# A change to a kernel

A Trainium2 kernel in Tile for eight cores. Each change is traced through the code before it is run; then its result is given, and at the end why.

## The inputs

From the reference program:

~~~python
kernel_name = 'mk_decoder_preln_d1_seqx_r4_0ad0e3'
~~~

The reference program's inputs, by name, type and shape, before any split over the cores:

~~~text
x: bfloat16 [8, 512, 256]
ctx_512: bfloat16 [8, 512, 128]
L0_attn_W_qkv: bfloat16 [768, 256]
L0_attn_b_qkv: bfloat16 [768]
L0_attn_W_out: bfloat16 [256, 256]
L0_attn_b_out: bfloat16 [256]
L0_xattn_Wk: bfloat16 [256, 256]
L0_xattn_bk: bfloat16 [256]
L0_xattn_Wq: bfloat16 [256, 256]
L0_xattn_bq: bfloat16 [256]
L0_xattn_Wv: bfloat16 [256, 256]
L0_xattn_bv: bfloat16 [256]
L0_xattn_Wck: bfloat16 [128, 256]
L0_xattn_bck: bfloat16 [256]
L0_xattn_Wcq: bfloat16 [256, 256]
L0_xattn_bcq: bfloat16 [256]
L0_xattn_Wcv: bfloat16 [128, 256]
L0_xattn_bcv: bfloat16 [256]
L0_xattn_Wp: bfloat16 [256, 256]
L0_xattn_bp: bfloat16 [256]
L0_ffn_Wg: bfloat16 [256, 16]
L0_ffn_w1: bfloat16 [16, 256, 1024]
L0_ffn_w2: bfloat16 [16, 1024, 256]
~~~

## The kernel

This version passes the check below. Parts that the changes do not touch are left out, as marked.

~~~python
import numpy as np
import ml_dtypes
import concourse.bass as bass
import concourse.tile as tile
from concourse import mybir
from concourse.libnrt import PhysicalAddress, get_dma_mask_from_physical, logical_to_physical_core_id
F32 = mybir.dt.float32
F16 = mybir.dt.float16
BF = mybir.dt.bfloat16
I32 = mybir.dt.int32
ALU = mybir.AluOpType
ACTF = mybir.ActivationFunctionType
AX = mybir.AxisListType
PSUM = bass.MemoryType.PSUM
NH = 16
BLK = 64
NOV = 7
NSLOT = NH * BLK + NOV * BLK
NPAIR = 12
CAP = 256
NRES = 13
LO, HI = 1e-30, 1e30
def input_shard_spec():
    ax = ("core_a", "core_b", "hbm")
    return {"x": (ax, None, None), "ctx_512": (ax, None, None)}
def _constants():
    p = np.arange(128)
    rot = np.zeros((128, 256), np.float32)
    for h in range(8):
        for j in range(16):
            rot[h * 16 + j, h * 32 + j] = 1.0
        for i in range(8):
            rot[h * 16 + 2 * i + 1, h * 32 + 16 + 2 * i] = -1.0
            rot[h * 16 + 2 * i, h * 32 + 16 + 2 * i + 1] = 1.0
    dup = np.zeros((128, 128), np.float32)
    for r in range(4):
        for j in range(16):
            for a in (0, 16):
                for b in (0, 16):
                    dup[r * 32 + a + j, r * 32 + b + j] = 1.0
    ident = np.eye(128, dtype=np.float32)
    upper = (p[:, None] < p[None, :]).astype(np.float32)
    ones = np.ones((128, 128), np.float32)
    theta = (1.0 / np.float32(10000.0) ** (np.arange(8, dtype=np.float32) / 8)).astype(np.float32)
    fr = np.arange(512, dtype=np.float32)[:, None] * theta[None, :]
    cs = np.zeros((128, 512), np.float32)
    for r in range(4):
        for j in range(16):
            cs[r * 32 + j] = np.cos(fr[:, j // 2])
            cs[r * 32 + 16 + j] = np.sin(fr[:, j // 2])
    b16a = np.concatenate([ident, rot], 1).astype(ml_dtypes.bfloat16)
    b16b = np.concatenate([upper, ones], 1).astype(ml_dtypes.bfloat16)
    h16 = np.concatenate([ident, dup], 1).astype(np.float16)
    mask4 = (p[:, None] // 32 == np.arange(16)[None, :] % 4).astype(np.float32)
    par = (p[:, None] // 16 % 2 == np.arange(2)[None, :]).astype(np.float32)
    mask8 = (p[:, None] // 16 == np.arange(16)[None, :] % 8).astype(np.float32)
    pidx = p[:, None] + 128.0 * np.arange(NPAIR)[None, :] + 1.0
    e64 = np.broadcast_to(np.arange(16) * float(BLK) + 1.0, (128, 16))
    eidx = np.broadcast_to(np.arange(16) + 100.0, (128, 16))
    thr = np.broadcast_to(np.arange(1, 4) * float(BLK), (128, 3))
    kk = np.broadcast_to(np.arange(NOV) * 1.0, (128, NOV))
    one16 = np.ones((128, 16))
    parts = (("ident", ident), ("pidx", pidx), ("e64", e64), ("eidx", eidx), ("thr", thr), ("kk", kk), ("one16", one16), ("ones", ones), ("mask8", mask8), ("mask4", mask4), ("par", par))
    f32 = np.concatenate([a for _, a in parts], 1).astype(np.float32)
    offs = {}
    o = 0
    for n, a in parts:
        offs[n] = (o, o + a.shape[1])
        o += a.shape[1]
    lower = (np.arange(8)[None, :] < np.arange(8)[:, None]).astype(np.float32)
    return b16a, b16b, h16, cs, np.ascontiguousarray(f32), offs, lower
def kernel(tc, ins, outs):
    nc = tc.nc
    out = outs[0]
    V, S, G, T = nc.vector, nc.scalar, nc.gpsimd, nc.tensor
# ... lines 76 to 81 left out
    d_low = nc.inline_tensor(lower_np, name="cst_low")
    pid = nc.sync.partition_id()
    W = lambda n: ins["L0_attn_" + n]
    X = lambda n: ins["L0_xattn_" + n]
    w1d, w2d, wgd = ins["L0_ffn_w1"], ins["L0_ffn_w2"], ins["L0_ffn_Wg"]
    import contextlib
    from collections import deque
    es = contextlib.ExitStack()
    with es:
        pool = lambda name, bufs=1, **k: es.enter_context(tc.tile_pool(name=name, bufs=bufs, **k))
        per = pool("per")
        wp = pool("ffnw")
        x2 = per.tile([128, 4, 256], F32, name="x2")
        xn3 = per.tile([128, 4, 256], F16, name="xn3")
        ohb = per.tile([128, 4, 16], BF, name="ohb")
        gate = per.tile([128, 4], F32, name="gate")
        lg3 = per.tile([128, 16], F32, name="lg3")
        st3 = per.tile([128, 4], F32, name="st3")
        lall = per.tile([128, 12, 16], F32, name="lall")
        cf = per.tile([128, f32_np.shape[1]], F32, name="cf")
        cba = per.tile([128, 384], BF, name="cba")
        cbb = per.tile([128, 256], BF, name="cbb")
        iota_h = per.tile([128, NSLOT], F16, name="iota_h")
        ch = per.tile([128, h16_np.shape[1]], F16, name="ch")
        low = per.tile([1, 8], F32, name="low")
        mhalf = per.tile([128, 4], F32, name="mhalf")
        cfs = lambda n: cf[:, fo[n][0]:fo[n][1]]
        ident_b, rot_b, upper_b, ones_b = cba[:, 0:128], cba[:, 128:384], cbb[:, 0:128], cbb[:, 128:256]
        ident_h, dup_h = ch[:, 0:128], ch[:, 128:256]
        w1s = wp.tile([128, NRES, 2, 1024], BF, name="w1s")
        w2s = wp.tile([128, NRES, 8, 256], BF, name="w2s")
        def attention_phase():
            at = contextlib.ExitStack()
            with at:
                ap_ = at.enter_context(tc.tile_pool(name="att", bufs=1))
                wk = at.enter_context(tc.tile_pool(name="wk", bufs=2))
                pp = at.enter_context(tc.tile_pool(name="pp", bufs=6))
                psS = at.enter_context(tc.tile_pool(name="psS", bufs=2, space=PSUM))
                psA = at.enter_context(tc.tile_pool(name="psA", bufs=2, space=PSUM))
                psM = at.enter_context(tc.tile_pool(name="psM", bufs=2, space=PSUM))
                _phase(ap_, wk, pp, psS, psA, psM)
        def _phase(ap_, wk, pp, psS, psA, psM):
            ET = mybir.EngineType
# ... lines 125 to 128 left out
            def mm_ps(shape, dt=F32):
                return psM.tile(shape, dt, name="mm", tag="mm")
            x_bf = ap_.tile([128, 4, 256], BF, name="x_bf", tag="sx")
            nc.sync.dma_start(out=x_bf[:], in_=ins["x"][0].rearrange("(t p) d -> p t d", p=128))
            nc.sync.dma_start(out=cba[:], in_=d_b16a[:, :])
            wqkv = ap_.tile([128, 6, 256], BF, name="wqkv", tag="sh3")
            nc.scalar.dma_start(out=wqkv[:], in_=W("W_qkv")[:, :].rearrange("(r p) d -> p r d", p=128))
            cs = ap_.tile([128, 512], F32, name="cs", tag="cs")
            nc.scalar.dma_start(out=cs[:], in_=d_cs[:, :])
            nc.sync.dma_start(out=ch[:], in_=d_h16[:, :])
            bv6 = ap_.tile([6, 128], BF, name="bv6", tag="bv6")
            nc.sync.dma_start(out=bv6[:], in_=W("b_qkv")[:].rearrange("(r p) -> r p", p=128))
            bias_bc = ap_.tile([128, 5, 256], BF, name="bias_bc")
            for i, ap in enumerate((W("b_qkv")[512:768], W("b_out")[:])):
                nc.sync.dma_start(out=bias_bc[:, i, :], in_=ap.partition_broadcast(128))
            wout = ap_.tile([128, 2, 256], BF, name="wout", tag="wout")
            nc.sync.dma_start(out=wout[:], in_=W("W_out")[:, :].rearrange("(r p) d -> p r d", p=128))
            ctx_bf = ap_.tile([128, 4, 128], BF, name="ctx_bf", tag="ctx_bf")
            nc.sync.dma_start(out=ctx_bf[:], in_=ins["ctx_512"][0].rearrange("(t p) d -> p t d", p=128))
            bv8 = ap_.tile([8, 128], BF, name="bv8")
# ... lines 149 to 151 left out
            for n in ("Wck", "Wcv", "Wcq", "Wk", "Wq", "Wv", "Wp"):
                k = 1 if n in ("Wck", "Wcv") else 2
                xw[n] = ap_.tile([128, k, 256], BF, name="x" + n)
# ... lines 155 to 159 left out
            wg_b = ap_.tile([128, 2, 16], BF, name="wg_b")
# ... lines 161 to 167 left out
            def ln_stats(src, mv):
                st = wk.tile([128, 6], F32, name="st")
                V.bn_stats(st[:], src)
                V.bn_aggr(mv, st[:])
            def ln_rstd(var, n):
                rs = wk.tile([128, n], F32, name="rs%d" % n)
                G.tensor_scalar_add(rs[:], var, 1e-5)
                rinst[0] = G.tensor_tensor(rs[:], rs[:], mhalf[:, 0:n], op=ALU.pow)
                return rs
            def evac(eng, dst, src):
                if eng is S:
                    S.copy(dst, src)
                else:
                    V.tensor_copy(dst, src)
            def transpose_to(dst, src, ident, dt, eng):
                ps = mm_ps([128, 2, 128], dt)
                for kt in range(2):
                    T.transpose(ps[:, kt, :], src[:, kt * 128:(kt + 1) * 128], ident)
                evac(eng, dst, ps[:])
            qbds = [ap_.tile([128, 16, 128], F16, name="qbd%d" % i) for i in range(3)]
            kT1 = ap_.tile([128, 4, 512], F16, name="kT1")
            qT1 = ap_.tile([128, 4, 512], F16, name="qT1")
            V1 = ap_.tile([128, 4, 16, 17], F16, name="V1")
            wqkT = ap_.tile([128, 2, 2, 512], F16, name="wqkT", tag="sh4a")
            xvT = ap_.tile([128, 2, 768], F16, name="xvT", tag="sh4b")
            xnT = xvT[:, :, 0:512]
            wvT = xvT[:, :, 512:768]
            woT = ap_.tile([128, 2, 256], F16, name="woT")
            x1 = ap_.tile([128, 4, 256], F32, name="x1")
# ... lines 197 to 200 left out
            def warm(n, cols=512):
                for _ in range(n):
                    T.matmul(dps[:, 0:cols], lhsT=qbds[1][:, 0, :], rhs=qbds[1][:, 1:1 + cols // 128, :], start=True, stop=True)
            dps = psA.tile([128, 512], F32, name="av", tag="av")
# ... lines 205 to 207 left out
            mv4 = ap_.tile([128, 4, 2], F32, name="mv4")
            rs4 = []
            for h in range(2):
                sts = [wk.tile([128, 6], F32, name="st") for _ in range(2)]
# ... lines 212 to 215 left out
                rs = wk.tile([128, 2], F32, name="rs2")
# ... lines 217 to 221 left out
            pst = psA.tile([128, 4, 2, 128], F16, name="av", tag="av")
            def xnorm(t):
                V.tensor_scalar(xns[:, t, :], x_bf[:, t, :], mv4[:, t, 0:1], rs4[t // 2][:, t % 2:t % 2 + 1], op0=ALU.subtract, op1=ALU.mult)
            wps = [psS.tile([128, 2, 2, 256], F32, name="s", tag="s") for _ in range(2)]
            def wrot(which, r):
                for kt in range(2):
                    T.matmul(wps[which][:, r, kt], lhsT=wqkv[:, 2 * which + r, kt * 128:(kt + 1) * 128], rhs=rot_b, start=True, stop=True)
            def wevac(eng, which, r):
                evac(eng, wqkT[:, which, :, r * 256:(r + 1) * 256], wps[which][:, r])
            def xnt(h, eng):
                for t in (2 * h, 2 * h + 1):
                    for kt in range(2):
                        T.transpose(pst[:, t, kt, :], xns[:, t, kt * 128:(kt + 1) * 128], ident_h)
                evac(eng, xnT[:, :, h * 256:(h + 1) * 256].rearrange("p k (t q) -> p k t q", t=2), pst[:, 2 * h:2 * h + 2].rearrange("p t k q -> p k t q"))
# ... lines 236 to 243 left out
            bcol = ap_.tile([128, 6], BF, name="bcol")
# ... lines 245 to 252 left out
            bext = ap_.tile([128, 2, 4], F32, name="bext")
            S.copy(bext[:], bext_ps[:])
            xnt(1, V)
            G.memset(qbds[2][:], 0.0)
            def wtrans(dst, src, base, eng):
                ps = mm_ps([128, 2, 256], BF)
                for kt in range(2):
                    for r in range(2):
                        T.transpose(ps[:, kt, r * 128:(r + 1) * 128], src[:, base + r, kt * 128:(kt + 1) * 128], ident_b)
                evac(eng, dst, ps[:])
            qas = {}
            def projq(g, c0, c1):
                ps = mm_ps([128, c1 - c0])
                for kt in range(2):
                    T.matmul(ps[:], lhsT=wqkT[:, 0, kt, g * 128:(g + 1) * 128], rhs=xnT[:, kt, c0:c1], start=kt == 0, stop=kt == 1)
                qas[g] = wk.tile([128, 512], F16, name="qa")
                V.scalar_tensor_tensor(qas[g][:, c0:c1], ps[:], bext[:, 0, g:g + 1], cs[:, c0:c1], op0=ALU.add, op1=ALU.mult)
            def projk(g):
                ps = mm_ps([128, 512])
                for kt in range(2):
                    T.matmul(ps[:], lhsT=wqkT[:, 1, kt, g * 128:(g + 1) * 128], rhs=xnT[:, kt, :], start=kt == 0, stop=kt == 1)
                V.scalar_tensor_tensor(kT1[:, g, :], ps[:], bext[:, 1, g:g + 1], cs[:], op0=ALU.add, op1=ALU.mult)
            def dupq(g, c0, c1):
                ps = mm_ps([128, c1 - c0])
                T.matmul(ps[:], lhsT=dup_h, rhs=qas[g][:, c0:c1], start=True, stop=True)
                S.copy(qT1[:, g, c0:c1], ps[:])
            def projv1(t):
                ps = mm_ps([128, 256])
                for kt in range(2):
                    T.matmul(ps[:], lhsT=xnT[:, kt, t * 128:(t + 1) * 128], rhs=wvT[:, kt, :], start=kt == 0, stop=kt == 1)
                V.tensor_tensor(V1[:, t, :, 0:16], hv(ps[:]), bview(0), op=ALU.add)
            def build1(t, buf, g=None, G_=None):
                b4 = buf[:].rearrange("p (G r a) q -> p G r a q", r=4, a=2)
                for r in range(4):
                    rows = slice(32 * r, 32 * r + 32)
                    if g is not None:
                        V.tensor_copy(b4[rows, g // 2, r, g % 2, :], qT1[rows, g, t * 128:(t + 1) * 128])
                    elif G_ is not None:
                        V.tensor_copy(b4[rows, G_, r, :, :], qT1[rows, 2 * G_:2 * G_ + 2, t * 128:(t + 1) * 128])
                    else:
                        V.tensor_copy(b4[rows, :, r, :, :], qT1[rows, :, t * 128:(t + 1) * 128].rearrange("p (G a) q -> p G a q", a=2))
            def build2(qT, t, buf):
                b4 = buf[:].rearrange("p (G r a) q -> p G r a q", r=4, a=2)
                for r in range(4):
                    rows = slice(32 * r, 32 * r + 32)
                    V.tensor_copy(b4[rows, :, r, :, :], qT[rows, :, :, t * 128:(t + 1) * 128])
# ... lines 299 to 301 left out
            def step(ent):
                try:
                    d = next(ent[0])
                    ent[1] = clock[0] + (1 if d is None else d)
                except StopIteration:
                    bg.remove(ent)
            def add_bg(gen, delay=1, key=None):
                bg.append([gen, clock[0] + delay, key])
            def pump():
                clock[0] += 1
                for ent in bg:
                    if ent[1] <= clock[0]:
                        step(ent)
                        return
            def require(key):
                while key not in done:
                    step(([e for e in bg if e[2] == key] or bg)[0])
            def scores(kT, qbd, hpg, causal, t, banks):
                ps = psS.tile([128, 2, 4, 128], F32, name="s", tag="s")
# ... lines 321 to 326 left out
                P = pp.tile([128, 2, 4, 128], BF, name="P", tag="P")
# ... lines 328 to 330 left out
                return P
            def av(P, Vx, acc, banks, first, last):
                for b, (h0, g, k) in enumerate(banks):
                    for r in range(4):
                        T.matmul(acc[:, h0 + r, :], lhsT=P[:, b, r, :], rhs=Vx[:, k, h0 + r, :], start=first and b == 0 and r == 0, stop=last and b == len(banks) - 1 and r == 3, skip_group_check=True)
            pend = []
            def flush(now):
                while True:
                    due = [e for e in pend if e[0] <= now]
                    if not due:
                        return
                    e = min(due, key=lambda x: x[0])
                    pend.remove(e)
                    e[1]()
            def attention(kT, qbd, Vx, t, hpg, causal, idx, finish, hook, pre, lag=2):
                acc = psA.tile([128, 16, 17], F32, name="av", tag="av")
# ... lines 347 to 352 left out
                for i, banks in enumerate(us):
                    pre(i)
                    P = scores(kT, qbd, hpg, causal, t, banks)
                    flush(clock[0])
                    def go(P=P, banks=banks):
                        issued[0] += 1
                        av(P, Vx, acc, banks, issued[0] == 1, issued[0] == len(us))
                        if issued[0] == len(us):
                            add_bg(finish(acc, idx), 3, "xp%d" % idx)
# ... lines 362 to 365 left out
            def normalise(acc, idx, dst):
                rec = wk.tile([128, 16, 1], F32, name="rec")
                V.reciprocal(rec[:], acc[:, :, 16:17])
                V.tensor_copy(lall[:, idx, :], acc[:, :, 16])
                V.tensor_tensor(dst, acc[:, :, 0:16], rec[:].to_broadcast([128, 16, 16]), op=ALU.mult)
            def out_proj(o, w, dst, res):
                oT = wk.tile([128, 2, 128], F16, name="oT")
                transpose_to(oT[:], o, ident_h, F16, V)
                yield 2
                ps = mm_ps([128, 256])
                for kt in range(2):
                    T.matmul(ps[:], lhsT=oT[:, kt, :], rhs=w[:, kt, :], start=kt == 0, stop=kt == 1)
                V.tensor_tensor(dst, ps[:], res, op=ALU.add)
            kTc = ap_.tile([128, 2, 512], F16, name="kTc")
            V2 = ap_.tile([128, 4, 16, 17], F16, name="V2", tag="sh3")
            VC = ap_.tile([128, 4, 16, 17], F16, name="VC", tag="sx")
            b8 = ap_.tile([128, 8], F32, name="b8")
            bm = ap_.tile([128, 2, 8], F32, name="bm")
# ... lines 384 to 397 left out
            def context():
                cT = ap_.tile([128, 4, 128], BF, name="cT")
# ... lines 400 to 416 left out
            kT2 = ap_.tile([128, 2, 512], F16, name="kT2")
            qT2 = ap_.tile([128, 2, 2, 512], F16, name="qT2", tag="sh4a")
            qTc = ap_.tile([128, 2, 2, 512], F16, name="qTc", tag="sh4b")
            x1b = x2
            def tl(a, t):
                return a[:, t] if isinstance(t, int) else a[:, bass.ds(t, 1)].squeeze(1)
            def tok(t):
                return slice(t * 128, (t + 1) * 128) if isinstance(t, int) else bass.ds(t * 128, 128)
            def xproj(t):
                mv = wk.tile([128, 2], F32, name="mv")
                ln_stats(tl(x1, t), mv[:])
                rs = ln_rstd(mv[:, 1:2], 1)
                xn = wk.tile([128, 256], F16, name="xn")
# ... lines 430 to 432 left out
                xT = wk.tile([128, 2, 128], F16, name="xT")
# ... lines 434 to 452 left out
            def finish1(t):
                def f(acc, idx):
                    o = wk.tile([128, 256], F16, name="o")
                    normalise(acc, idx, hv(o[:]))
                    def g():
                        yield from out_proj(o[:], woT, x1[:, t, :], xb[:, t, :])
                        yield from xproj(t)
                    return g()
                return f
            wg32 = ap_.tile([128, 2, 16], F32, name="wg32")
            wgc = ap_.tile([128, 2, 16], F32, name="wgc")
            wpg = ap_.tile([128, 3, 2, 16], BF, name="wpg")
            def gate_weights():
# ... lines 466 to 475 left out
                wpT = ap_.tile([128, 2, 256], F32, name="wpT", tag="cs")
# ... lines 477 to 482 left out
                res = ap_.tile([128, 2, 16], F32, name="wpres")
# ... lines 484 to 488 left out
            def gate_tail(t, lg, nm, mv, rs):
                V.tensor_scalar(tl(xn3, t), tl(x2, t), mv, rs, op0=ALU.subtract, op1=ALU.mult)
                nr = wk.tile([128, 1], F32, name="nr")
                V.tensor_tensor(nr[:], nm, rs, op=ALU.mult)
                ex = wk.tile([128, 16], F32, name="ex")
                sm = wk.tile([128, 1], F32, name="sm")
                S.activation(ex[:], lg, ACTF.Exp, bias=nr[:], scale=rs, accum_out=sm[:])
                V.reciprocal((gate[:, t:t + 1] if isinstance(t, int) else gate[:, bass.ds(t, 1)]), sm[:])
            def gating(t, lg_t=None, st_t=None):
                xfT = wk.tile([128, 2, 128], F32, name="xfT")
                src = tl(x2, t)
                if not isinstance(t, int):
                    held = wk.tile([128, 256], F32, name="ok")
# ... lines 502 to 504 left out
                if lg_t is None:
                    lg_t = wk.tile([128, 16], F32, name="lg")
                    st_t = wk.tile([128, 4], F32, name="st4")
# ... lines 508 to 517 left out
                eq = wk.tile([128, 16], F32, name="eq")
                V.tensor_scalar(eq[:], lg, nm, 0.0, op0=ALU.add, op1=ALU.is_ge)
                V.scalar_tensor_tensor(eq[:], eq[:], -100.0, cfs("eidx"), op0=ALU.mult, op1=ALU.add)
                mi = wk.tile([128, 1], F32, name="mi")
# ... lines 522 to 526 left out
            def finishk(t):
                def f(acc, idx):
                    if t == 3:
                        o = wk.tile([128, 256], F16, name="y")
                        normalise(acc, idx, hv(o[:]))
                        return early(o)
                    ok_[t] = wk.tile([128, 256], F32, name="ok")
                    normalise(acc, idx, hv(ok_[t][:]))
                    return iter(())
                return f
            def check_sums(src, n):
                ok = wk.tile([128, n, 16], F32, name="ok%d" % n)
                V.tensor_scalar(ok[:], src, LO, None, op0=ALU.is_ge)
                V.scalar_tensor_tensor(ok[:], src, HI, ok[:], op0=ALU.is_le, op1=ALU.mult)
                okm = wk.tile([128, 1], F32, name="okm%d" % n)
                V.tensor_reduce(okm[:], ok[:], axis=AX.XY, op=ALU.min)
                return okm
            def early_logits():
                xfT = wk.tile([128, 2, 128], F32, name="xfT")
                transpose_to(xfT[:], x1b[:, 3, :], cfs("ident"), F32, V)
                yield 2
                ps = mm_ps([128, 16])
                for kt in range(2):
                    T.matmul(ps[:], lhsT=xfT[:, kt, :], rhs=wgc[:, kt, :], start=kt == 0, stop=kt == 1)
                lgpre = wk.tile([128, 16], F32, name="lg")
                V.tensor_copy(lgpre[:], ps[:])
                ok_["pre"] = lgpre
            def add_logits(oT, stop):
                for kt in range(2):
                    for i in range(3):
                        T.matmul(ok_["lg"][:], lhsT=oT[:, kt, :], rhs=wpg[:, i, kt, :], start=False, stop=stop and kt == 1 and i == 2, skip_group_check=True)
            def early(o):
                ok_["okm"] = check_sums(lall[:, 0:11, :], 11)
                oT = wk.tile([128, 2, 128], F16, name="oT")
                transpose_to(oT[:], o[:], ident_h, F16, V)
                yield 2
                lgp = psA.tile([128, 16], F32, name="av", tag="av")
# ... lines 564 to 570 left out
            def finishc(t):
                def f(acc, idx):
# ... lines 573 to 575 left out
                    oc = wk.tile([128, 256], F32, name="oc")
                    normalise(acc, idx, hv(oc[:]))
                    y = wk.tile([128, 256], F16, name="y")
                    V.tensor_tensor(y[:], ok_[t][:], oc[:], op=ALU.add)
                    def g():
                        yield from out_proj(y[:], xw["Wp"], x2[:, t, :], x1b[:, t, :])
                        yield 2
                        yield from gating(t)
# ... lines 584 to 589 left out
            def prep(j):
                if j >= len(seq):
                    return
                kind, t = seq[j]
                bufs[j] = qbds[j % 3]
                if kind == "a":
                    build1(t, bufs[j])
                else:
                    require("xp%d" % t)
                    if kind == "c" and t == 0:
                        require("ctx")
                    build2(qTc if kind == "c" else qT2, t, bufs[j])
            bufs[0] = qbds[0]
            bufs[1] = qbds[1]
            def first(g):
                dupq(g, 0, 128)
                build1(0, bufs[0], g)
            def rest(g):
                projq(g, 128, 512)
                dupq(g, 128, 512)
# ... lines 610 to 619 left out
            def group(g):
                projq(g, 0, 128)
                projk(g)
                first(g)
# ... lines 624 to 637 left out
            def pre(j):
                def f(i):
                    for g in steps.get((j, i), ()):
                        g()
                return f
# ... lines 643 to 651 left out
            with tc.manual_schedule(engines={ET.DVE}):
# ... lines 653 to 656 left out
                dum = psS.tile([128, 512], F32, name="s", tag="s")
                def warm(n):
                    for _ in range(n):
                        T.matmul(dum[:], lhsT=w1s[:, 0, 0, 0:128], rhs=w1s[:, 0, 0, 0:512], start=True, stop=True)
                okm_a = ok_["okm"]
                rec = wk.tile([128, 16, 1], F32, name="rec")
                V.reciprocal(rec[:], acc[:, :, 16:17])
                y = wk.tile([128, 256], F16, name="y")
                V.tensor_tensor(hv(y[:]), acc[:, :, 0:16], rec[:].to_broadcast([128, 16, 16]), op=ALU.mult)
                warm(3)
                oT = wk.tile([128, 2, 128], F16, name="oT")
# ... lines 668 to 685 left out
                eq = wk.tile([128, 16], F32, name="eq")
                V.tensor_scalar(eq[:], lgp[:], nm, 0.0, op0=ALU.add, op1=ALU.is_ge)
                bad = wk.tile([1, 1], I32, name="bad")
# ... lines 689 to 691 left out
                mi = wk.tile([128, 1], F32, name="mi")
# ... lines 693 to 696 left out
            def exact_heads(sp, t, kT, qT, Vx, sh, mask, madd, dst):
                with tc.For_i(0, 16) as h:
                    g = bass.ds((h >> sh).with_bounds(min_val=0, max_val=(16 >> sh) - 1), 1)
                    q = (qT[:, g, tok(t)] if sh == 2 else qT[:, g, bass.ds((h & 1).with_bounds(min_val=0, max_val=1), 1), tok(t)].squeeze(1)).squeeze(1)
                    qm = ap_.tile([128, 128], F16, name="qm", tag="bv6")
# ... lines 702 to 705 left out
                    if madd is not None:
                        src = ap_.tile([128, 512], F32, name="sc", tag="cs")
                        V.tensor_tensor(src[:], sp_[:], madd[:, bass.ds(384 - t * 128, 512)], op=ALU.add)
                    nm = sp.tile([128, 1], F32, name="snm")
                    V.tensor_reduce(nm[:], src[:], axis=AX.X, op=ALU.max, negate=True)
                    S.mul(nm[:], nm[:], 0.25)
                    P = pp.tile([128, 512], F16, name="sP", tag="P")
                    S.activation(P[:], src[:], ACTF.Exp, scale=0.25, bias=nm[:])
                    pt = psS.tile([128, 4, 128], F16, name="s", tag="s")
                    for k in range(4):
                        T.transpose(pt[:, k, :], P[:, k * 128:(k + 1) * 128], ident_h)
                    PT = pp.tile([128, 4, 128], F16, name="sPT", tag="P")
                    S.copy(PT[:], pt[:])
                    acc = psA.tile([128, 17], F32, name="av", tag="av")
                    for k in range(4):
                        T.matmul(acc[:], lhsT=PT[:, k, :], rhs=Vx[:, k, bass.ds(h, 1), :].squeeze(1), start=k == 0, stop=k == 3)
                    rec = sp.tile([128, 1], F32, name="srec")
                    V.reciprocal(rec[:], acc[:, 16:17])
                    V.tensor_scalar(dst[:, bass.ds(h, 1), :].squeeze(1), acc[:, 0:16], rec[:], None, op0=ALU.mult)
            with tc.If(rbad != 0):
                with tc.tile_pool(name="safe", bufs=1) as sp:
                    for t in range(4):
                        xr = wk.tile([128, 256], BF, name="xr", tag="xn")
                        nc.sync.dma_start(out=xr[:], in_=ins["x"][0, t * 128:(t + 1) * 128, :])
                        G.tensor_tensor(x1[:, t, :], xr[:], bias_bc[:, 1, :], op=ALU.add)
                    madd = sp.tile([128, 896], BF, name="madd")
                    G.memset(madd[:], 0.0)
                    G.affine_select(out=madd[:], in_=madd[:], pattern=[[-1, 896]], compare_op=ALU.is_ge, fill=-1.0e30, base=384, channel_multiplier=1)
                    so = ap_.tile([128, 16, 16], F16, name="so", tag="wout")
                    so2 = ap_.tile([128, 16, 16], F16, name="so2", tag="ctx_bf")
# ... lines 736 to 742 left out
                    with tc.For_i(0, 4) as t:
                        exact_heads(sp, t, kT2, qT2, V2, 3, cfs("mask8"), madd, so)
                        exact_heads(sp, t, kTc, qTc, VC, 3, cfs("mask8"), None, so2)
                        y = wk.tile([128, 256], F16, name="y")
# ... lines 747 to 754 left out
        with contextlib.ExitStack() as mo:
            tw = dict(reuse_waits="tile")
            mp = mo.enter_context(tc.tile_pool(name="moe", bufs=1, **tw))
            m2 = mo.enter_context(tc.tile_pool(name="moe2", bufs=2, **tw))
            ovp = mo.enter_context(tc.tile_pool(name="ovp", bufs=4, **tw))
            psR = mo.enter_context(tc.tile_pool(name="psR", bufs=2, space=PSUM, **tw))
            psH = mo.enter_context(tc.tile_pool(name="psH", bufs=2, space=PSUM, **tw))
            psO = mo.enter_context(tc.tile_pool(name="psO", bufs=1, space=PSUM, **tw))
            nlate = NH - NRES
            late = mp.tile([128, nlate, 2, 2048], BF, name="late", tag="lr")
            lates = [late[:, i] for i in range(nlate)]
            def load_late():
                G.memset(late[:, :, :, 0:1], 0.0)
                for i in range(nlate):
                    nc.sync.dma_start(out=lates[i][:, 0, :].rearrange("p (k f) -> p k f", k=2), in_=w1d[NRES + i].rearrange("(k p) f -> p k f", p=128))
                    nc.sync.dma_start(out=lates[i][:, 1, :].rearrange("p (k f) -> p k f", k=8), in_=w2d[NRES + i].rearrange("(k p) f -> p k f", p=128))
            rk = psR.tile([128, 5, 16], F32, name="rk", tag="r")
            rks = mp.tile([128, 5, 16], F32, name="rks")
            rank4, cnt = rks[:, 0:4, :], rks[:, 4, :]
            bc = lambda a: a.unsqueeze(1).to_broadcast([128, 4, 16])
            slotS = mp.tile([128, 4], F32, name="slotS")
            nr = mp.tile([128, 1], F32, name="nr3")
            nm3 = st3[:, 0:1]
            stq = mp.tile([128, 4], F32, name="stq")
            rs3, mv3, nb = stq[:, 0:1], stq[:, 1:3], stq[:, 3:4]
            def token_slots():
                T.matmul(rk[:, 0:4, :], lhsT=upper_b, rhs=ohb[:], start=True, stop=False, skip_group_check=True)
                for u in range(4):
                    T.matmul(rk[:, u + 1:5, :], lhsT=ones_b, rhs=ohb[:, u:u + 1, :].to_broadcast([128, 4 - u, 16]), start=False, stop=u == 3, skip_group_check=True)
                dum = psH.tile([128, 512], F32, name="hp", tag="hp")
                T.matmul(dum[:], lhsT=cfs("ident"), rhs=x2[:, 0:2, :], start=True, stop=True)
                st = mp.tile([128, 6], F32, name="st")
                V.bn_stats(st[:], x2[:, 3, :])
                S.copy(rks[:], rk[:])
                lt = mp.tile([128, 4, 16], F32, name="lt")
                rke = mp.tile([128, 4, 16], F32, name="rke")
                V.scalar_tensor_tensor(lt[:], rk[:, 0:4, :], float(BLK), ohb[:], op0=ALU.is_lt, op1=ALU.mult)
                V.bn_aggr(mv3, st[:])
                V.tensor_tensor(rke[:], rk[:, 0:4, :], bc(cfs("e64")), op=ALU.add)
                G.tensor_scalar_add(rs3, mv3[:, 1:2], 1e-5)
                G.tensor_tensor(rs3, rs3, mhalf[:, 0:1], op=ALU.pow)
                V.tensor_tensor(lt[:], lt[:], rke[:], op=ALU.mult)
                V.tensor_reduce(slotS[:], lt[:], axis=AX.X, op=ALU.add)
                G.tensor_scalar(nb, mv3[:, 0:1], -1.0, rs3, op0=ALU.mult, op1=ALU.mult)
                S.activation(xn3[:, 3, :], x2[:, 3, :], ACTF.Identity, bias=nb, scale=rs3)
                G.tensor_tensor(nr[:], nm3, rs3, op=ALU.mult)
            allc = mp.tile([1, 8, 16], F32, name="allc")
            groups = [list(range(8))]
            def exchange_counts():
                with tc.collective(replica_groups=groups, shared_outs=[allc[:]], sems=1) as cc:
                    cc.remote_dma_broadcast_einops(allc[:], rks[0:1, 4, :], remote_sem=cc.sems[0], repeat="R p f -> S p R f")
                    cc.wait_inc(cc.sems[0], 16, acquire=[allc[:]])
            XT = mp.tile([128, 2, NSLOT], F16, name="XT")
            onehs = [mp.tile([128, 4, 512], BF, name="oneh%d" % i) for i in range(2)]
            nchunk = [0]
            def onehot(c0, c1, slot):
                oneh = onehs[nchunk[0] % 2]
                nchunk[0] += 1
                for t in range(4):
                    V.tensor_scalar(oneh[:, t, :c1 - c0], iota_h[:, c0:c1], slot[:, t:t + 1], None, op0=ALU.is_equal)
                return oneh
            def dispatch(c0, c1, oneh):
                n = c1 - c0
                for kt in range(2):
                    ps = psR.tile([128, 512], F32, name="d", tag="r")
                    for t in range(4):
                        T.matmul(ps[:, :n], lhsT=xn3[:, t, kt * 128:(kt + 1) * 128], rhs=oneh[:, t, :n], start=t == 0, stop=t == 3)
                    if kt == 0:
                        S.copy(XT[:, kt, c0:c1], ps[:, :n])
                    else:
                        V.tensor_copy(XT[:, kt, c0:c1], ps[:, :n])
            OV0, OV1 = NH * BLK, (NH + 4) * BLK
            ovw = {}
            def load_overflow(k):
                ek = nc.sync.value_load(eki[0:1, k:k + 1], min_val=0, max_val=15)
                a = ovp.tile([128, 2, 1024], BF, name="ov1")
                b = ovp.tile([128, 8, 256], BF, name="ov2")
                nc.sync.dma_start(out=a[:], in_=w1d[bass.ds(ek, 1)].rearrange("o (k p) f -> p (o k) f", p=128))
                nc.sync.dma_start(out=b[:], in_=w2d[bass.ds(ek, 1)].rearrange("o (k p) f -> p (o k) f", p=128))
                ovw[k] = (a, b)
            def slot_cols(slot, name, eng):
                sbc = mp.tile([128, 4, 128], F16, name="sbc" + name)
                eng.tensor_copy(sbc[:], slot[:].unsqueeze(2).to_broadcast([128, 4, 128]))
                return sbc
            def slot_rows(sbc, name):
                ps = psR.tile([128, 4, 128], F32, name="sr", tag="r")
                for t in range(4):
                    T.matmul(ps[:, t, :], lhsT=sbc[:, t, :], rhs=ident_h, start=True, stop=True)
                srow = mp.tile([128, 512], F16, name="srow" + name)
                S.copy(srow[:], ps[:].rearrange("p a b -> p (a b)"))
                return srow
            base = mp.tile([128, 16], F32, name="base")
            valid = mp.tile([128, 4, 16], F32, name="valid")
            gv = mp.tile([128, 4], F32, name="gv")
            eki = mp.tile([128, NOV + 1], I32, name="eki")
            slotO = mp.tile([128, 4], F32, name="slotO")
            srows = {}
            def earlier_counts():
                base1 = mp.tile([1, 8, 16], F32, name="base1")
                V.tensor_tensor(base1[:], allc[:], low[:].unsqueeze(2).to_broadcast([1, 8, 16]), op=ALU.mult)
                psb = psR.tile([128, 8, 16], F32, name="pb", tag="r")
                T.matmul(psb[:], lhsT=cfs("ones")[0:1, :], rhs=base1[:], start=True, stop=True)
                V.tensor_reduce(base[:], psb[:].rearrange("p c e -> p e c"), axis=AX.X, op=ALU.add)
            def overflow_slots():
                keep = mp.tile([128, 16], F32, name="keep")
                V.tensor_scalar(keep[:], base[:], -1.0, float(CAP), op0=ALU.mult, op1=ALU.add)
                V.tensor_tensor(keep[:], keep[:], cnt, op=ALU.min)
                t3 = mp.tile([128, 16, 3], F32, name="t3")
                V.tensor_tensor(t3[:], keep[:].unsqueeze(2).to_broadcast([128, 16, 3]), cfs("thr").unsqueeze(1).to_broadcast([128, 16, 3]), op=ALU.is_gt)
                nb = mp.tile([128, 16], F32, name="nb")
                V.tensor_reduce(nb[:], t3[:], axis=AX.X, op=ALU.add)
                inc = mp.tile([128, 16], F32, name="inc")
                V.tensor_tensor_scan(inc[:], cfs("one16"), nb[:], 0.0, op0=ALU.mult, op1=ALU.add)
                k7 = mp.tile([128, NOV, 16], F32, name="k7")
                V.tensor_tensor(k7[:], inc[:].unsqueeze(1).to_broadcast([128, NOV, 16]), cfs("kk").unsqueeze(2).to_broadcast([128, NOV, 16]), op=ALU.is_le)
                ekf = mp.tile([128, NOV + 1], F32, name="ekf")
                V.tensor_reduce(ekf[:, 0:NOV], k7[:], axis=AX.X, op=ALU.add)
                V.tensor_copy(ekf[:, NOV:], inc[:, 15:16])
                V.tensor_scalar_min(eki[:], ekf[:], 15.0)
                for k in range(4):
                    load_overflow(k)
                dd = mp.tile([128, 16], F32, name="dd")
                V.tensor_tensor(dd[:], inc[:], nb[:], op=ALU.subtract)
                V.tensor_scalar(dd[:], dd[:], float(BLK), float(NH * BLK - BLK + 1), op0=ALU.mult, op1=ALU.add)
                gr = mp.tile([128, 4, 16], F32, name="gr")
                V.tensor_tensor(gr[:], rank4, bc(base[:]), op=ALU.add)
                V.scalar_tensor_tensor(valid[:], gr[:], float(CAP), ohb[:], op0=ALU.is_lt, op1=ALU.mult)
                V.scalar_tensor_tensor(gr[:], rank4, float(BLK), valid[:], op0=ALU.is_ge, op1=ALU.mult)
                so = mp.tile([128, 4, 16], F32, name="so")
                V.tensor_tensor(so[:], rank4, bc(dd[:]), op=ALU.add)
                V.tensor_tensor(so[:], so[:], gr[:], op=ALU.mult)
                V.tensor_reduce(slotO[:], so[:], axis=AX.X, op=ALU.add)
                V.tensor_reduce(gv[:], valid[:], axis=AX.X, op=ALU.add)
                V.tensor_tensor(gv[:], gv[:], gate[:], op=ALU.mult)
            def overflow_dispatch():
                srows[1] = slot_rows(slot_cols(slotO, "O", V), "O")
                dispatch(OV0, OV1, onehot(OV0, OV1, slotO))
            def first_rows():
                srows[0] = slot_rows(sbc, "S")
                earlier_counts()
            accs = [psO.tile([128, 2, 256], F32, name="acc%d" % i) for i in range(2)]
            def wts(blk):
                if NRES <= blk < NH:
                    l = lates[blk - NRES]
                    return l[:, 0, :].rearrange("p (k f) -> p k f", k=2), l[:, 1, :].rearrange("p (k f) -> p k f", k=8)
                if blk < NH:
                    return w1s[:, blk], w2s[:, blk]
                return ovw[blk - NH]
            def hidden(p):
                blks = [b for b in (2 * p, 2 * p + 1) if b < NH + NOV]
                hT = m2.tile([128, 8, 2, BLK], BF, name="hT")
                hp = psH.tile([128, 8, 2, BLK], F32, name="hp", tag="hp")
                for j, blk in enumerate(blks):
                    a, _ = wts(blk)
                    for ft in range(8):
                        for kt in range(2):
                            T.matmul(hp[:, ft, j, :], lhsT=a[:, kt, ft * 128:(ft + 1) * 128], rhs=XT[:, kt, blk * BLK:(blk + 1) * BLK], start=kt == 0, stop=kt == 1)
                nb_ = len(blks)
                S.activation(hT[:, :, 0:nb_, :], hp[:, :, 0:nb_, :], ACTF.Relu)
                return blks, hT
            def second(p, blks, hT):
                yp = psR.tile([128, 256], F32, name="yp", tag="r")
                for ft in range(8):
                    for j, blk in enumerate(blks):
                        _, b = wts(blk)
                        T.matmul(yp[j * 64:(j + 1) * 64, :], lhsT=hT[:, ft, j, :], rhs=b[:, ft, :], start=ft == 0, stop=ft == 7)
                rows = 64 * len(blks)
                y = m2.tile([128, 256], BF, name="ysb")
                V.tensor_copy(y[:rows], yp[:rows])
                gm = m2.tile([128, 512], BF, name="gm")
                V.tensor_scalar(gm[:], srows[int(p >= NH // 2)][:], cfs("pidx")[:, p:p + 1], None, op0=ALU.is_equal)
                return rows, y, gm
            def combine(p, rows, y, gm, last):
                for t in range(4):
                    T.matmul(accs[t // 2][:, t % 2, :], lhsT=gm[:rows, t * 128:(t + 1) * 128], rhs=y[:rows], start=p == 0 and t % 2 == 0, stop=last, skip_group_check=True)
            def run(ps_, last, hooks={}):
                st1 = st2 = None
                for p in list(ps_) + [None, None]:
                    if p in hooks:
                        hooks[p]()
                    nxt = (p,) + hidden(p) if p is not None else None
                    n2 = (st1[0],) + second(*st1) if st1 else None
                    if st2:
                        combine(*st2, last=last == st2[0])
                    st1, st2 = nxt, n2
            with tc.manual_schedule(engines={mybir.EngineType.DVE, mybir.EngineType.Activation}):
                token_slots()
                exchange_counts()
                sbc = slot_cols(slotS, "S", G)
                load_late()
                oh = [onehot(0, 512, slotS), onehot(512, 1024, slotS)]
                dispatch(0, 512, oh[0])
                sm = mp.tile([128, 1], F32, name="sm3")
                ex = mp.tile([128, 16], F32, name="ex3")
                S.activation(ex[:], lg3[:], ACTF.Exp, bias=nr[:], scale=rs3, accum_out=sm[:])
                dispatch(512, 1024, oh[1])
                V.reciprocal(gate[:, 3:4], sm[:])
            run(range(10), None, {1: first_rows, 2: overflow_slots, 4: overflow_dispatch})
            pe_order.close()
            nov = nc.values_load(eki[0:1, NOV:NOV + 1], min_val=0, max_val=15)
            with tc.If(nov > 4):
                for k in range(4, NOV):
                    load_overflow(k)
                dispatch(OV1, NSLOT, onehot(OV1, NSLOT, slotO))
                run(range(10, NPAIR), NPAIR - 1)
            osb = mp.tile([128, 4, 256], BF, name="osb")
            for t in range(4):
                V.scalar_tensor_tensor(osb[:, t, :], accs[t // 2][:, t % 2, :], gv[:, t:t + 1], x2[:, t, :], op0=ALU.mult, op1=ALU.add)
            recv = mp.tile([128, 8, 4, 256], BF, name="recv", tag="lr")
            with tc.collective(replica_groups=groups, shared_outs=[recv[:]], sems=1) as cc:
                for arm in tc.SwitchCoreId([mybir.EngineType.Pool]):
                    rank_ = arm.logical % 8
                    l0 = arm.logical - rank_
                    node = arm.pa.node_id
                    ph = lambda l: logical_to_physical_core_id(l, node)
                    me = arm.pa.phys
                    if rank_ == 0:
                        cc.wait_entry_barrier(synchronizes=[recv[:]])
                        tot = 0
                        for r in range(1, 8):
                            tot += bin(get_dma_mask_from_physical(ph(l0 + r), me)).count("1")
                        cc.wait_inc(cc.sems[0], tot, acquire=[recv[:]])
                    else:
                        dst = PhysicalAddress.from_phys(ph(l0), node_id=node)
                        cc.remote_dma(recv[:, rank_], osb[:], remote_sem=cc.sems[0], pid=dst.pnc, routing_id=dst.rid, dma_engine_mask=get_dma_mask_from_physical(me, ph(l0)))
            od = out[:, :, :].rearrange("b (t p) d -> p b t d", p=128)
            with tc.If(pid == 0):
                nc.sync.dma_start(out=od[:, 0], in_=osb[:])
                nc.sync.dma_start(out=od[:, 1:8].rearrange("p b t d -> p (b t) d"), in_=recv[:, 1:8].rearrange("p b t d -> p (b t) d"))
~~~

## The check

Each version is built for the chip and then run in the instruction-level simulator with its race detector on. The run must end, and the outputs must be finite and agree with the reference within bounds. A version can fail by a data race, a semaphore race, a deadlock, NaN or inf, wrong values, a read of memory that it has not written, or a refusal by the build. The simulator fills memory that was never written with NaN and refuses most reads of bytes that still belong to an earlier tile. Tile gives a tile its slot at its first write; tiles of one tag take their slots in the order in which the code first writes them, while other ready work may be reordered; a deadlock over slots is found when the kernel is built. The race detector takes semaphore waits and drains, with what follows from them, as order. Queue order serves between TensorE's matmuls and transposes, except in the row-tile case below; on another engine it does not order a compute instruction's write after an earlier compute instruction's read, whatever the distance. It also counts as data races, when nothing orders them, two engines on one PSUM bank and 32-partition quadrant, reads included; two matmuls from different row tiles of one tiling mode into one bank and quadrant; and two Pool instructions in which different Q7 cores both read or both write the same 16 partitions, the cores being counted from each operand's start partition. A wait on an engine's compute instruction covers its earlier compute instructions. Most reads of SBUF or PSUM bytes last written under another tensor's name are refused, padding included.

## Change 1, to the kernel above

~~~diff
--- before.py
+++ after.py
@@ -55,6 +55,8 @@
     par = (p[:, None] // 16 % 2 == np.arange(2)[None, :]).astype(np.float32)
     mask8 = (p[:, None] // 16 == np.arange(16)[None, :] % 8).astype(np.float32)
     pidx = p[:, None] + 128.0 * np.arange(NPAIR)[None, :] + 1.0
+    pidx[:, NPAIR - 2:] = p[:, None] + 64.0 * np.arange(NH + 4, NH + 6)[None, :] + 1.0
+    pidx = np.concatenate([pidx, p[:, None] + 64.0 * (NH + 6) + 1.0], 1)
     e64 = np.broadcast_to(np.arange(16) * float(BLK) + 1.0, (128, 16))
     eidx = np.broadcast_to(np.arange(16) + 100.0, (128, 16))
     thr = np.broadcast_to(np.arange(1, 4) * float(BLK), (128, 3))
@@ -901,7 +903,7 @@
                     return w1s[:, blk], w2s[:, blk]
                 return ovw[blk - NH]
             def hidden(p):
-                blks = [b for b in (2 * p, 2 * p + 1) if b < NH + NOV]
+                blks = [2 * p, 2 * p + 1]
                 hT = m2.tile([128, 8, 2, BLK], BF, name="hT")
                 hp = psH.tile([128, 8, 2, BLK], F32, name="hp", tag="hp")
                 for j, blk in enumerate(blks):
@@ -912,31 +914,65 @@
                 nb_ = len(blks)
                 S.activation(hT[:, :, 0:nb_, :], hp[:, :, 0:nb_, :], ACTF.Relu)
                 return blks, hT
-            def second(p, blks, hT):
+            def second(p, blks, hT, spare=False):
                 yp = psR.tile([128, 256], F32, name="yp", tag="r")
                 for ft in range(8):
                     for j, blk in enumerate(blks):
                         _, b = wts(blk)
                         T.matmul(yp[j * 64:(j + 1) * 64, :], lhsT=hT[:, ft, j, :], rhs=b[:, ft, :], start=ft == 0, stop=ft == 7)
                 rows = 64 * len(blks)
-                y = m2.tile([128, 256], BF, name="ysb")
+                if spare:
+                    y, gm = onehs[1][:, 1, 0:256], onehs[1][:, 0, :]
+                else:
+                    y, gm = m2.tile([128, 256], BF, name="ysb"), m2.tile([128, 512], BF, name="gm")
                 V.tensor_copy(y[:rows], yp[:rows])
-                gm = m2.tile([128, 512], BF, name="gm")
                 V.tensor_scalar(gm[:], srows[int(p >= NH // 2)][:], cfs("pidx")[:, p:p + 1], None, op0=ALU.is_equal)
                 return rows, y, gm
-            def combine(p, rows, y, gm, last):
+            def combine(p, rows, y, gm, last=False):
                 for t in range(4):
                     T.matmul(accs[t // 2][:, t % 2, :], lhsT=gm[:rows, t * 128:(t + 1) * 128], rhs=y[:rows], start=p == 0 and t % 2 == 0, stop=last, skip_group_check=True)
-            def run(ps_, last, hooks={}):
+            def run(ps_, hooks={}):
                 st1 = st2 = None
-                for p in list(ps_) + [None, None]:
+                for p in list(ps_) + [None]:
                     if p in hooks:
                         hooks[p]()
                     nxt = (p,) + hidden(p) if p is not None else None
                     n2 = (st1[0],) + second(*st1) if st1 else None
                     if st2:
-                        combine(*st2, last=last == st2[0])
+                        combine(*st2)
                     st1, st2 = nxt, n2
+                return st2
+            def single(i):
+                k = i + 4
+                c = bass.ds(i * BLK + OV1, BLK)
+                ek = nc.sync.value_load(eki[0:1, bass.ds(k, 1)], min_val=0, max_val=15)
+                a = ovp.tile([128, 2, 1024], BF, name="ov1")
+                b = ovp.tile([128, 8, 256], BF, name="ov2")
+                nc.sync.dma_start(out=a[:], in_=w1d[bass.ds(ek, 1)].rearrange("o (k p) f -> p (o k) f", p=128))
+                nc.sync.dma_start(out=b[:], in_=w2d[bass.ds(ek, 1)].rearrange("o (k p) f -> p (o k) f", p=128))
+                oneh = onehs[0]
+                for t in range(4):
+                    V.tensor_scalar(oneh[:, t, 0:BLK], iota_h[:, c], slotO[:, t:t + 1], None, op0=ALU.is_equal)
+                hp = psH.tile([128, 8, 2, BLK], F32, name="hp", tag="hp")
+                for kt in range(2):
+                    for t in range(4):
+                        T.matmul(hp[:, 0, kt, :], lhsT=xn3[:, t, kt * 128:(kt + 1) * 128], rhs=oneh[:, t, 0:BLK], start=t == 0, stop=t == 3)
+                xk = XT[:, :, OV1:OV1 + BLK]
+                V.tensor_copy(xk, hp[:, 0])
+                hp = psH.tile([128, 8, BLK], F32, name="hp", tag="hp")
+                for ft in range(8):
+                    for kt in range(2):
+                        T.matmul(hp[:, ft, :], lhsT=a[:, kt, ft * 128:(ft + 1) * 128], rhs=xk[:, kt, :], start=kt == 0, stop=kt == 1)
+                hT = m2.tile([128, 8, BLK], BF, name="hT", tag="hT")
+                S.activation(hT[:], hp[:], ACTF.Relu)
+                yp = psH.tile([BLK, 256], F32, name="hp", tag="hp")
+                for ft in range(8):
+                    T.matmul(yp[:], lhsT=hT[:, ft, :], rhs=b[:, ft, :], start=ft == 0, stop=ft == 7)
+                y, gm = onehs[1][0:BLK, 1, 0:256], onehs[1][:, 0, :]
+                V.tensor_copy(y[:], yp[:])
+                V.tensor_scalar(gm[:], srows[1][:], cfs("pidx")[:, bass.ds(i + (NPAIR - 2), 1)], None, op0=ALU.is_equal)
+                for t in range(4):
+                    T.matmul(accs[t // 2][:, t % 2, :], lhsT=gm[0:BLK, t * 128:(t + 1) * 128], rhs=y[:], start=False, stop=False, skip_group_check=True)
             with tc.manual_schedule(engines={mybir.EngineType.DVE, mybir.EngineType.Activation}):
                 token_slots()
                 exchange_counts()
@@ -949,19 +985,20 @@
                 S.activation(ex[:], lg3[:], ACTF.Exp, bias=nr[:], scale=rs3, accum_out=sm[:])
                 dispatch(512, 1024, oh[1])
                 V.reciprocal(gate[:, 3:4], sm[:])
-            run(range(10), None, {1: first_rows, 2: overflow_slots, 4: overflow_dispatch})
+            st = run(range(9), {1: first_rows, 2: overflow_slots, 4: overflow_dispatch})
+            nov = nc.values_load(eki[0:1, NOV:NOV + 1], min_val=0, max_val=15)
+            with tc.If(nov > 2):
+                combine(9, *second(9, *hidden(9), spare=True))
+                with tc.If(nov > 4):
+                    with tc.For_i(0, NOV - 4) as i:
+                        single(i)
+            combine(*st, last=True)
             pe_order.close()
-            nov = nc.values_load(eki[0:1, NOV:NOV + 1], min_val=0, max_val=15)
-            with tc.If(nov > 4):
-                for k in range(4, NOV):
-                    load_overflow(k)
-                dispatch(OV1, NSLOT, onehot(OV1, NSLOT, slotO))
-                run(range(10, NPAIR), NPAIR - 1)
             osb = mp.tile([128, 4, 256], BF, name="osb")
             for t in range(4):
                 V.scalar_tensor_tensor(osb[:, t, :], accs[t // 2][:, t % 2, :], gv[:, t:t + 1], x2[:, t, :], op0=ALU.mult, op1=ALU.add)
-            recv = mp.tile([128, 8, 4, 256], BF, name="recv", tag="lr")
-            with tc.collective(replica_groups=groups, shared_outs=[recv[:]], sems=1) as cc:
+            recv = mp.tile([128, 4, 8, 256], BF, name="recv", tag="lr")
+            with tc.collective(replica_groups=groups, shared_outs=[recv[:]], sems=4) as cc:
                 for arm in tc.SwitchCoreId([mybir.EngineType.Pool]):
                     rank_ = arm.logical % 8
                     l0 = arm.logical - rank_
@@ -973,11 +1010,14 @@
                         tot = 0
                         for r in range(1, 8):
                             tot += bin(get_dma_mask_from_physical(ph(l0 + r), me)).count("1")
-                        cc.wait_inc(cc.sems[0], tot, acquire=[recv[:]])
+                        for t in range(4):
+                            cc.wait_inc(cc.sems[t], tot, acquire=[recv[:, t]])
                     else:
                         dst = PhysicalAddress.from_phys(ph(l0), node_id=node)
-                        cc.remote_dma(recv[:, rank_], osb[:], remote_sem=cc.sems[0], pid=dst.pnc, routing_id=dst.rid, dma_engine_mask=get_dma_mask_from_physical(me, ph(l0)))
+                        for t in range(4):
+                            cc.remote_dma(recv[:, t, rank_], osb[:, t], remote_sem=cc.sems[t], pid=dst.pnc, routing_id=dst.rid, dma_engine_mask=get_dma_mask_from_physical(me, ph(l0)))
             od = out[:, :, :].rearrange("b (t p) d -> p b t d", p=128)
             with tc.If(pid == 0):
                 nc.sync.dma_start(out=od[:, 0], in_=osb[:])
-                nc.sync.dma_start(out=od[:, 1:8].rearrange("p b t d -> p (b t) d"), in_=recv[:, 1:8].rearrange("p b t d -> p (b t) d"))
+                for t in range(4):
+                    nc.sync.dma_start(out=od[:, 1:8, t], in_=recv[:, t, 1:8])
~~~

### Trace

1. The hunks in order.
   - `_constants`: `pidx` columns 10 and 11 are rewritten and a thirteenth column is added.
   - `hidden`: the filter on `blks` goes.
   - `second`: a `spare` option puts `y` and `gm` in `onehs[1]` instead of the `m2` tags "ysb" and "gm".
   - `combine` and `run`: `last` gets a default, one trailing `None` goes, and `st2` is returned.
   - `single(i)` is new: one overflow block with dynamic indices, using tags "ov1", "ov2", "hp", "hT".
   - The tail: pairs 0 to 8 unconditionally, pair 9 under `nov > 2`, a loop of three blocks under `nov > 4`, then a deferred `combine` and a later `pe_order.close()`.
   - The gather: `recv` becomes [128, 4, 8, 256], with four semaphores, four remote DMAs per sender and four output DMAs.

2. Constants. Column 10 is p + 64·20 + 1, column 11 is p + 64·21 + 1, and column 12 is p + 64·22 + 1. The offsets come from `a.shape[1]`, and `cf` takes its width from `f32_np.shape[1]`, so later fields shift consistently. The width goes from 360 to 361 fp32, 1440 to 1444 bytes; with 32-byte padding that is 32 bytes of growth. Columns 0 to 9 keep 128p, so `second(9)` is unaffected. The line that loads `cf` is left out.

3. MoE space in bytes per partition. The persistent tiles come to about 119,900, of which `w1s` and `w2s` are 53,248 each.
   - The largest MoE tiles: `late` 24,576, `ovp` 4·8,192 = 32,768, `onehs` 8,192, `XT` 5,888.
   - The `m2` tiles are hT 4,096, ysb 1,024 and gm 2,048.
   - `srow` and `sbc` take 4,096, `osb` 2,048, `allc` and `base1` 1,024, and small tiles near 2,800.
   - The sum is near 208,500 against about 212,800.

   `single` adds no tag: its `hT` is smaller than the existing slot. The attention total cannot be formed, since parts are left out; its growth is 32 bytes.

4. `run(range(9))` by hand. At p=0, `hidden(0)` runs. At p=1, `hidden(1)` and `second(0)` run. At p=2, `hidden(2)`, `second(1)` and `combine(0)` run. At p=8, `hidden(8)`, `second(7)` and `combine(6)` run. At `None`, `second(8)` and `combine(7)` run, and `st2 = (8, rows, y, gm)` is returned. The hooks at 1, 2 and 4 still fire. The dispatch for columns 1024 to 1279 is issued at p=4, before `hidden(8)`. Every pair is combined once, pair 8 by `combine(*st, last=True)`.

5. Can pair 8's held `y` and `gm` be overwritten inside the branches? Both lie in `m2`, and neither `second(9, ..., spare=True)` nor `single` takes a "ysb" or "gm" slot. No wait for a slot can depend on the deferred combine, so a cycle over those two tags is also excluded.

6. Spare storage. The onehot calls use `onehs[0]`, `onehs[1]`, then `onehs[0]`. The last reader of `onehs[1]` is `dispatch(512, 1024, oh[1])`, well before. `y` occupies index 1, columns 0 to 255, and `gm` occupies index 0, all 512 columns: disjoint. Both are bf16 and fully written by VectorE before TensorE reads them. In `single` the same tile is rewritten after the previous `combine` reads; Tile tracks this as a write after a read, and each loop edge carries a full barrier.

7. `single` with numbers. For i=0, k=4, the columns are 1280 to 1343 and the `pidx` column is 10. For i=1 they are 5, 1344 and 11. For i=2 they are 6, 1408 to 1471 and 12, and `NSLOT` is 1472. No index leaves its range. `XT[:, :, 1280:1344]` is written by `V.tensor_copy(xk, hp[:, 0])` before the hidden matmuls read it.

   With nov=5 the trips for k=5 and 6 still run. `eki` there is capped at 15, so the weights are valid. No `slotO` matches those columns, so the block contributes zeros.

8. PSUM in `single`. "hp" has two slots of two banks, `psR` has two banks and `psO` two: eight in all. Three "hp" tiles are made per trip: the first is released by the VectorE copy, the second by the activation, and the third takes the first's slot. Each read precedes the next need, so no slot cycle appears.

   The kt=0 and kt=1 groups share a bank, and kt=1 begins with `start=True`. The Trainium skill's PSUM page says this clears the bank's bits but not its data. The kt=0 group is already complete, so its sums stay. The eight `ft` groups close one after another in the same way. The `yp` group is [64, 256] with K=128 and fits one bank.

9. Accumulation into `accs`. Start is set only at p=0 for t=0 and t=2, and all later writes carry `start=False`. `single` contracts 64 rows from partition 0 while `combine` contracts 128 rows from partition 0. Is this a conflict of row tiles? Both begin at row 0 and have different tile heights, so they are not two row tiles of one tiling mode, and queue order serves. VectorE reads `accs` only after the deferred combine.

10. Conditions. Overflow blocks 0 and 1 form pair 8, always run; 2 and 3 form pair 9, needed only for nov ≥ 3; 4 to 6 are needed for nov ≥ 5. These match `nov > 2` and `nov > 4`. Nesting the second inside the first loses nothing. The weights k=0 to 3 fill the four "ov1" and "ov2" slots; pair 9 reads k=2 and 3 without reallocating. The loop's loads take slots whose readers are already issued.

11. Operands. `iota_h[:, c]` uses an even fp16 offset. The scalar `cfs("pidx")[:, bass.ds(...)]` is a [128, 1] fp32 column. `value_load` on `eki[0:1, bass.ds(k, 1)]` has a register-held address; printed lines show dynamic slices for engine operands and DMAs, but no dynamic `value_load`. The control flow now also lies before `pe_order.close()`, whose opening is left out. Neither is shown to be refused.

12. The gather. `tot` sums one mask count per sender for one DMA. Each sender now makes one DMA per t, each on `cc.sems[t]`, so every semaphore receives exactly `tot`, with one wait each. Could one t's wait be met by another t's increments? The semaphores are separate, so it cannot.

    The waits acquire `recv[:, t]`, and the output reads `recv[:, t, 1:8]`, which ranks 1 to 7 wrote. Shapes on both sides are [128, 7, 256]. Slot 0 is never read. The entry barrier still covers all of `recv`, which reuses `late`'s "lr" slot after the last `late` reader in pair 7.

13. Weighing. No fault follows from the printed lines. The riskiest new access is the rewriting of `onehs[1]` while pair 8's combine is still pending, closed by `y, gm = onehs[1][:, 1, 0:256], onehs[1][:, 0, :]`, whose bytes differ from the held `m2` tiles. What remains is a refusal by the build over the dynamic `value_load` or the branches inside `pe_order`. The forecast is a pass.

Verdict before the run: it passes the check (chance of passing: 75 in 100).

### Result

The version passed the check.

## Why change 1 passed

A near version deadlocked:

~~~text
concourse.bass_interp.DeadlockException: Deadlock detected!
Tile gm_3215 (needed by I-3160, BassTileConditionalBlock from kernel.py::989) is waiting for a slot of tag 'gm' (without tag= or offset=, a tile's tag is its name) of pool 'moe2' (bufs=2); only 1 of that tag's slots is held (by gm_3140), but this control-flow block can't start until as many are free as its body uses.
If the tiles on a line above must be live at the same time, raise bufs= for their tag or give some of them another tag.
Core 0, ins I-3298, InstMatmult from kernel.py::931 deadlocked waiting for instruction I-3160, BassTileConditionalBlock from kernel.py::989 to start in instruction I-3298
[cut]
~~~

From that version to this one:

~~~diff
--- before.py
+++ after.py
@@ -915,5 +915,5 @@
                 S.activation(hT[:, :, 0:nb_, :], hp[:, :, 0:nb_, :], ACTF.Relu)
                 return blks, hT
-            def second(p, blks, hT):
+            def second(p, blks, hT, spare=False):
                 yp = psR.tile([128, 256], F32, name="yp", tag="r")
                 for ft in range(8):
@@ -922,7 +922,9 @@
                         T.matmul(yp[j * 64:(j + 1) * 64, :], lhsT=hT[:, ft, j, :], rhs=b[:, ft, :], start=ft == 0, stop=ft == 7)
                 rows = 64 * len(blks)
-                y = m2.tile([128, 256], BF, name="ysb")
+                if spare:
+                    y, gm = onehs[1][:, 1, 0:256], onehs[1][:, 0, :]
+                else:
+                    y, gm = m2.tile([128, 256], BF, name="ysb"), m2.tile([128, 512], BF, name="gm")
                 V.tensor_copy(y[:rows], yp[:rows])
-                gm = m2.tile([128, 512], BF, name="gm")
                 V.tensor_scalar(gm[:], srows[int(p >= NH // 2)][:], cfs("pidx")[:, p:p + 1], None, op0=ALU.is_equal)
                 return rows, y, gm
@@ -956,6 +958,6 @@
                     for t in range(4):
                         T.matmul(hp[:, 0, kt, :], lhsT=xn3[:, t, kt * 128:(kt + 1) * 128], rhs=oneh[:, t, 0:BLK], start=t == 0, stop=t == 3)
-                xk = m2.tile([128, 2, BLK], F16, name="gm", tag="gm")
-                V.tensor_copy(xk[:], hp[:, 0])
+                xk = XT[:, :, OV1:OV1 + BLK]
+                V.tensor_copy(xk, hp[:, 0])
                 hp = psH.tile([128, 8, BLK], F32, name="hp", tag="hp")
                 for ft in range(8):
@@ -967,7 +969,6 @@
                 for ft in range(8):
                     T.matmul(yp[:], lhsT=hT[:, ft, :], rhs=b[:, ft, :], start=ft == 0, stop=ft == 7)
-                y = m2.tile([BLK, 256], BF, name="hT", tag="hT")
+                y, gm = onehs[1][0:BLK, 1, 0:256], onehs[1][:, 0, :]
                 V.tensor_copy(y[:], yp[:])
-                gm = m2.tile([128, 512], BF, name="gm", tag="gm")
                 V.tensor_scalar(gm[:], srows[1][:], cfs("pidx")[:, bass.ds(i + (NPAIR - 2), 1)], None, op0=ALU.is_equal)
                 for t in range(4):
@@ -988,5 +989,5 @@
             nov = nc.values_load(eki[0:1, NOV:NOV + 1], min_val=0, max_val=15)
             with tc.If(nov > 2):
-                combine(9, *second(9, *hidden(9)))
+                combine(9, *second(9, *hidden(9), spare=True))
                 with tc.If(nov > 4):
                     with tc.For_i(0, NOV - 4) as i:
~~~

The place most likely to break was the deferred `combine(*st, last=True)`. `run` now returns pair 8's `y` and `gm`, which stay live in `m2` (bufs=2) across `with tc.If(nov > 2):`, because their reader comes after the block.

The rule comes from the message: a control-flow block "can't start until as many are free as its body uses". It must find the slots its body needs free beforehand, and where the reader's engine is held to the written order, as TensorE is here until `pe_order.close()`, a reader placed after it cannot run first.

In the near version the body made three "gm" tiles, one in `second(9, *hidden(9))` and two in `single`, for `xk` and `gm`. One slot was held by `gm_3140`, pair 8's, the only "gm" tile whose last reader follows the block. The other slot alone was not enough for the body, so the block waited. The matmul `I-3298`, from `combine`'s line, waited for the block: a cycle.

This version's body takes no "gm" or "ysb" slot. With `spare=True` the code uses `y, gm = onehs[1][:, 1, 0:256], onehs[1][:, 0, :]`, and `single` uses the same tile plus `xk = XT[:, :, OV1:OV1 + BLK]`. Those bytes are free: the last matmuls to read `onehs[1]` before the block belong to `dispatch(512, 1024, oh[1])`. "hT" is still taken inside, but `second(8)` has been issued before the block, so no later reader holds it.

The trace in hindsight. The forecast was right. Step 5 decided it: neither the spare pair nor `single` takes a "ysb" or "gm" slot, so no slot wait can depend on the deferred combine. It did not state that a block needs its slots free before it starts; the message supplies that.

Step 11 left two doubts open; the pass settles that the build accepts the dynamic `value_load` and the branches before `pe_order.close()`. Step 3 could form no total for the attention phase, whose tiles are partly left out; the build settles space for this version. Step 9's account of row tiles was a reading, and the detector raised nothing; whether the chip agrees is not run.

To carry over. When a tile's last reader is moved past a conditional block in Tile, list the pool tags the block's whole body takes, nested loops included, and check that enough slots are free before it starts without that reader.
